# A change to a kernel

A Trainium2 kernel in Tile. Each change is traced through the code before it is run; then its result is given, and at the end why.

## The inputs

The reference program's inputs, by name, type and shape:

~~~text
x: float32 [3327, 1024]
adj: float32 [3327, 3327]
L0_gnn_adj_scaling_factor: float32 []
L0_gnn_weight: float32 [1024, 1024]
L0_gnn_wgt_alpha: float32 []
L0_gnn_act_alpha: float32 []
L0_gnn_act_alpha2: float32 []
L1_gnn_W: float32 [8, 1024, 64]
L1_gnn_a1: float32 [8, 64]
L1_gnn_a2: float32 [8, 64]
L1_gnn_W1: float32 [256, 512]
L1_gnn_b1: float32 [256]
L1_gnn_W2: float32 [256, 256]
L1_gnn_b2: float32 [256]
L1_gnn_W3: float32 [512, 256]
L1_gnn_b3: float32 [512]
L1_gnn_W4: float32 [1024, 512]
L1_gnn_b4: float32 [1024]
~~~

## The kernel

This version passes the check below.

~~~python
from contextlib import ExitStack
import concourse.bass as bass
import concourse.tile as tile
from concourse import mybir
from concourse._compat import with_exitstack
from concourse.masks import make_identity
F32 = mybir.dt.float32
BF16 = mybir.dt.bfloat16
AF = mybir.ActivationFunctionType
ALU = mybir.AluOpType
AX = mybir.AxisListType
PSUM = bass.MemoryType.PSUM
DRAM = bass.MemoryType.DRAM
P = 128
N = 3327
T = (N + P - 1) // P
NP = T * P
F = 1024
KF = F // P
FC = F // 512
NH = 8
HD = 64
EMB = NH * HD
HG = 4
D1, D2, D3 = 256, 256, 512
EPS = 1e-5
SLOPE = 0.2
NEG = -(2.0**53)
LOWEST = -3.0e38
ROUND = 12582912.0
QA = 15.0
QW = 7.0
def rows_of(t):
    return min(P, N - t * P)
@with_exitstack
def two_layer_kernel(
    ctx: ExitStack,
    tc: tile.TileContext,
    x: bass.AP,
    adj: bass.AP,
    adj_t: bass.AP,
    asf: bass.AP,
    w0: bass.AP,
    wgt_alpha: bass.AP,
    act_alpha: bass.AP,
    act_alpha2: bass.AP,
    w_heads: bass.AP,
    a1: bass.AP,
    a2: bass.AP,
    w1t: bass.AP,
    b1: bass.AP,
    w2t: bass.AP,
    b2: bass.AP,
    w3t: bass.AP,
    b3: bass.AP,
    w4t: bass.AP,
    b4: bass.AP,
    out: bass.AP,
):
    nc = tc.nc
    const = ctx.enter_context(tc.tile_pool(name="const", bufs=1))
    dram = ctx.enter_context(tc.tile_pool(name="dram", bufs=1, space=DRAM))
    small = ctx.enter_context(tc.tile_pool(name="small", bufs=4))
    ident = const.tile([P, P], F32, name="ident")
    make_identity(nc, ident)
    ident_b = const.tile([P, P], BF16, name="ident_b")
    nc.vector.tensor_copy(ident_b, ident)
    ones = const.tile([P, P], F32, name="ones")
    nc.gpsimd.memset(ones, 1.0)
    x1_d = dram.tile([N, F], F32, name="x1_d")
    wh_d = dram.tile([N, EMB], F32, name="wh_d")
    enc_d = dram.tile([N, EMB], F32, name="enc_d")
    src_all = const.tile([P, T, NH], F32, name="src_all")
    dst_all = const.tile([P, T, NH], F32, name="dst_all")
    def scalar(ap, name):
        t = const.tile([P, 1], F32, name=name)
        nc.sync.dma_start(t, ap.rearrange("(o d) -> o d", o=1).to_broadcast([P, 1]))
        return t
    def reciprocal(t, name):
        r = const.tile([P, 1], F32, name=name)
        nc.vector.reciprocal(r, t)
        return r
    def scaled(t, c, name):
        r = const.tile([P, 1], F32, name=name)
        nc.vector.tensor_scalar(r, t, c, None, ALU.mult)
        return r
    asf_t = scalar(asf, "asf_t")
    wa_t = scalar(wgt_alpha, "wa_t")
    aa_t = scalar(act_alpha, "aa_t")
    aa2_t = scalar(act_alpha2, "aa2_t")
    r_asf = reciprocal(asf_t, "r_asf")
    r_wa = reciprocal(wa_t, "r_wa")
    r_aa = reciprocal(aa_t, "r_aa")
    r_aa2 = reciprocal(aa2_t, "r_aa2")
    act_delta = scaled(aa_t, 1.0 / QA, "act_delta")
    wgt_delta = scaled(wa_t, 1.0 / QW, "wgt_delta")
    sup_delta = scaled(aa2_t, 1.0 / QA, "sup_delta")
    def inverse_std(var, n, eps, tag):
        v = small.tile([P, 1], F32, tag=f"{tag}v", name=f"{tag}v")
        nc.vector.tensor_scalar(v[:n], var, eps, None, ALU.add)
        s = small.tile([P, 1], F32, tag=f"{tag}s", name=f"{tag}s")
        nc.scalar.activation(s[:n], v[:n], AF.Sqrt)
        r = small.tile([P, 1], F32, tag=f"{tag}r", name=f"{tag}r")
        nc.vector.reciprocal(r[:n], s[:n])
        q = small.tile([P, 1], F32, tag=f"{tag}q", name=f"{tag}q")
        nc.vector.scalar_tensor_tensor(q[:n], v[:n], r[:n], s[:n], ALU.mult, ALU.add)
        nc.vector.tensor_scalar(q[:n], q[:n], 0.5, None, ALU.mult)
        nc.vector.reciprocal(r[:n], q[:n])
        return r
    def normalised(dst, src, n):
        stats = small.tile([P, FC, 6], F32, tag="stats", name="stats")
        for c in range(FC):
            nc.vector.bn_stats(stats[:n, c, :], src[:n, c * 512 : (c + 1) * 512])
        mv = small.tile([P, 2], F32, tag="mv", name="mv")
        nc.vector.bn_aggr(mv[:n], stats[:n].rearrange("p c s -> p (c s)"))
        r = inverse_std(mv[:n, 1:2], n, EPS, "ln")
        nc.vector.tensor_scalar(dst[:n], src[:n], mv[:n, 0:1], r[:n], ALU.subtract, ALU.mult)
    with tc.tile_pool(name="supp", bufs=1) as supp:
        s_int = supp.tile([P, T, F], F32, name="s_int")
        with tc.tile_pool(name="wq", bufs=1) as wqp, tc.tile_pool(
            name="s1", bufs=2
        ) as s1, tc.tile_pool(name="s1_tp", bufs=2, space=PSUM) as tp_ps, tc.tile_pool(
            name="s1_mm", bufs=2, space=PSUM
        ) as mm_ps:
            w = wqp.tile([P, KF, F], F32, name="w")
            for k in range(KF):
                nc.sync.dma_start(w[:, k, :], w0[k * P : (k + 1) * P, :])
            w_int = wqp.tile([P, KF, F], BF16, name="w_int")
            def total(parts, tag):
                col = small.tile([P, 1], F32, tag=f"{tag}c", name=f"{tag}c")
                nc.vector.tensor_reduce(col, parts, AX.X, ALU.add)
                ps = mm_ps.tile([P, F], F32, tag="mm", name=f"{tag}p")
                nc.tensor.matmul(ps[:, 0:1], ones, col, start=True, stop=True)
                return ps[:, 0:1]
            sums = small.tile([P, KF], F32, name="sums")
            nc.vector.tensor_reduce(sums, w, AX.X, ALU.add)
            mean = small.tile([P, 1], F32, name="mean")
            nc.vector.tensor_scalar(mean, total(sums, "wm"), 1.0 / (F * F), None, ALU.mult)
            squares = small.tile([P, KF], F32, name="squares")
            for k in range(KF):
                nc.vector.tensor_scalar(w[:, k, :], w[:, k, :], mean, None, ALU.subtract)
                sq = s1.tile([P, F], F32, tag="ws", name="sq")
                nc.scalar.activation(sq, w[:, k, :], AF.Square, accum_out=squares[:, k : k + 1])
            var = small.tile([P, 1], F32, name="var")
            nc.vector.tensor_scalar(var, total(squares, "wv"), 1.0 / (F * F - 1), None, ALU.mult)
            r_std = inverse_std(var, P, 0.0, "w")
            for k in range(KF):
                wk = w[:, k, :]
                nc.vector.tensor_scalar(wk, wk, r_std, r_wa, ALU.mult, ALU.mult)
                nc.vector.tensor_scalar(wk, wk, 1.0, -1.0, ALU.min, ALU.max)
                nc.vector.tensor_scalar(wk, wk, QW, ROUND, ALU.mult, ALU.add)
                nc.scalar.activation(w_int[:, k, :], wk, AF.Copy, bias=-ROUND)
            for t in range(T):
                n = rows_of(t)
                xt = s1.tile([P, F], F32, name="xt", bufs=3)
                nc.sync.dma_start(xt[:n], x[t * P : t * P + n, :])
                normalised(xt, xt, n)
                nc.vector.tensor_scalar(xt[:n], xt[:n], 0.0, r_aa[:n], ALU.max, ALU.mult)
                nc.vector.tensor_scalar(xt[:n], xt[:n], 1.0, QA, ALU.min, ALU.mult)
                xq = s1.tile([P, F], BF16, name="xq")
                nc.vector.tensor_scalar(xq[:n], xt[:n], ROUND, -ROUND, ALU.add, ALU.add)
                tp = tp_ps.tile([P, KF, P], BF16, name="tp")
                for k in range(KF):
                    nc.tensor.transpose(tp[:, k, :n], xq[:n, k * P : (k + 1) * P], ident_b[:n, :n])
                xqt = s1.tile([P, KF, P], BF16, name="xqt")
                nc.scalar.copy(xqt[:, :, :n], tp[:, :, :n])
                mm = mm_ps.tile([P, F], F32, tag="mm", name="mm")
                for c in range(FC):
                    for k in range(KF):
                        nc.tensor.matmul(
                            mm[:n, c * 512 : (c + 1) * 512],
                            xqt[:, k, :n],
                            w_int[:, k, c * 512 : (c + 1) * 512],
                            start=(k == 0),
                            stop=(k == KF - 1),
                        )
                st = s_int[:n, t, :]
                nc.scalar.activation(st, mm[:n], AF.Copy, scale=act_delta[:n])
                nc.vector.tensor_scalar(st, st, wgt_delta[:n], 0.0, ALU.mult, ALU.max)
                nc.vector.tensor_scalar(st, st, r_aa2[:n], 1.0, ALU.mult, ALU.min)
                nc.vector.tensor_scalar(st, st, QA, ROUND, ALU.mult, ALU.add)
                nc.scalar.activation(st, st, AF.Copy, bias=-ROUND)
        with tc.tile_pool(name="wh", bufs=1) as whp, tc.tile_pool(
            name="at", bufs=2
        ) as atp, tc.tile_pool(name="s2", bufs=2) as s2, tc.tile_pool(
            name="s2_mm", bufs=2, space=PSUM
        ) as mm_ps, tc.tile_pool(name="s2_tp", bufs=2, space=PSUM) as tp_ps, tc.tile_pool(
            name="s2_wh", bufs=2, space=PSUM
        ) as wh_ps:
            whead = whp.tile([P, KF, EMB], F32, name="whead")
            nc.sync.dma_start(whead, w_heads.rearrange("(k p) e -> p k e", p=P))
            a1_t = whp.tile([P, EMB], F32, name="a1_t")
            nc.sync.dma_start(a1_t, a1.partition_broadcast(P))
            a2_t = whp.tile([P, EMB], F32, name="a2_t")
            nc.sync.dma_start(a2_t, a2.partition_broadcast(P))
            def heads(t, h):
                n = rows_of(t)
                ht = s2.tile([P, KF, P], F32, name="ht", bufs=1)
                for g in range(KF // 4):
                    tp = tp_ps.tile([P, 4, P], F32, name="tp2")
                    for q in range(4):
                        k = 4 * g + q
                        nc.tensor.transpose(tp[:, q, :n], h[:n, k * P : (k + 1) * P], ident[:n, :n])
                    nc.scalar.activation(ht[:, 4 * g : 4 * g + 4, :n], tp[:, :, :n], AF.Relu)
                whm = wh_ps.tile([P, EMB], F32, name="whm")
                for k in range(KF):
                    nc.tensor.matmul(
                        whm[:n], ht[:, k, :n], whead[:, k, :], start=(k == 0), stop=(k == KF - 1)
                    )
                wht = s2.tile([P, EMB], F32, name="wht")
                nc.scalar.copy(wht[:n], whm[:n])
                nc.gpsimd.dma_start(wh_d[t * P : t * P + n, :], wht[:n])
                for a_t, e_all in ((a1_t, src_all), (a2_t, dst_all)):
                    prod = s2.tile([P, EMB], F32, name="prod")
                    nc.vector.tensor_tensor(prod[:n], wht[:n], a_t[:n], ALU.mult)
                    nc.vector.tensor_reduce(
                        e_all[:n, t, :], prod[:n].rearrange("p (h d) -> p h d", d=HD), AX.X, ALU.add
                    )
            before = None
            for t in range(T):
                n = rows_of(t)
                at = atp.tile([P, T, P], F32, name="at")
                nc.sync.dma_start(at, adj_t[t])
                xt = s2.tile([P, F], F32, name="xt2")
                nc.sync.dma_start(xt[:n], x[t * P : t * P + n, :])
                mm = mm_ps.tile([P, F], F32, name="mm2")
                for j in range(T):
                    m = rows_of(j)
                    for c in range(FC):
                        nc.tensor.matmul(
                            mm[:n, c * 512 : (c + 1) * 512],
                            at[:m, j, :n],
                            s_int[:m, j, c * 512 : (c + 1) * 512],
                            start=(j == 0),
                            stop=(j == T - 1),
                        )
                y = s2.tile([P, F], F32, name="y")
                nc.scalar.activation(y[:n], mm[:n], AF.Copy, scale=r_asf[:n])
                nc.vector.tensor_scalar(y[:n], y[:n], asf_t[:n], sup_delta[:n], ALU.mult, ALU.mult)
                nc.vector.tensor_tensor(xt[:n], xt[:n], y[:n], ALU.add)
                nc.gpsimd.dma_start(x1_d[t * P : t * P + n, :], xt[:n])
                normalised(y, xt, n)
                if before is not None:
                    heads(*before)
                before = (t, y)
            heads(*before)
    with tc.tile_pool(name="rows", bufs=1) as rowp, tc.tile_pool(
        name="whg", bufs=1
    ) as whgp, tc.tile_pool(name="adjp", bufs=2) as adjp, tc.tile_pool(
        name="zp", bufs=3
    ) as zp, tc.tile_pool(name="ptp", bufs=4) as ptp, tc.tile_pool(
        name="s3", bufs=2
    ) as s3, tc.tile_pool(name="s3_tp", bufs=4, space=PSUM) as tp_ps, tc.tile_pool(
        name="s3_h", bufs=2, space=PSUM
    ) as h_ps:
        chunks = [range(c, min(c + 4, T)) for c in range(0, T, 4)]
        ones_row = const.tile([P, T, HG], F32, name="ones_row")
        nc.gpsimd.memset(ones_row, 1.0)
        def head_rows(g):
            dst = rowp.tile([P, HG, NP], F32, name="dst")
            for t in range(T):
                n = rows_of(t)
                diag = s3.tile([P, HG, P], F32, name="diag")
                for h in range(HG):
                    e = dst_all[:n, t, g * HG + h : g * HG + h + 1]
                    nc.vector.tensor_scalar(diag[:n, h, :], ident[:n], e, None, ALU.mult)
                ps = tp_ps.tile([P, HG, P], F32, tag="tp", name="dst_ps")
                nc.tensor.matmul(ps, ones[:n], diag[:n], start=True, stop=True)
                nc.scalar.copy(dst[:, :, t * P : (t + 1) * P], ps)
            return dst
        def head_features(g):
            whg = whgp.tile([P, T, HG, HD + 1], F32, name="whg")
            cols = slice(g * HG * HD, (g + 1) * HG * HD)
            nc.vector.memset(whg[:, T - 1], 0.0)
            for h in range(HG):
                c = slice(g * HG * HD + h * HD, g * HG * HD + (h + 1) * HD)
                nc.sync.dma_start(
                    whg[:, : T - 1, h, :HD],
                    wh_d[: (T - 1) * P, c].rearrange("(t p) d -> p t d", p=P),
                )
            n = rows_of(T - 1)
            nc.sync.dma_start(
                whg[:n, T - 1, :, :HD],
                wh_d[(T - 1) * P :, cols].rearrange("p (h d) -> p h d", d=HD),
            )
            nc.vector.tensor_copy(whg[:, : T - 1, :, HD], ones_row[:, : T - 1])
            nc.vector.tensor_copy(whg[:n, T - 1, :, HD], ones_row[:n, T - 1])
            return whg
        def softmax(t, g, h, mask, dst):
            n = rows_of(t)
            src = src_all[:n, t, g * HG + h : g * HG + h + 1]
            z = zp.tile([P, NP], F32, name="z")
            top = small.tile([P, 1], F32, name="top")
            nc.vector.tensor_tensor_reduce(
                z[:n], mask[:n], dst[:n, h, :], 1.0, LOWEST, ALU.add, ALU.max, top[:n]
            )
            low = small.tile([P, 1], F32, name="low")
            nc.vector.tensor_scalar(low[:n], top[:n], src, -1.0, ALU.add, ALU.mult)
            nc.vector.scalar_tensor_tensor(low[:n], low[:n], SLOPE, low[:n], ALU.mult, ALU.min)
            nc.scalar.activation(z[:n], z[:n], AF.Identity, bias=src)
            nc.vector.scalar_tensor_tensor(z[:n], z[:n], SLOPE, z[:n], ALU.mult, ALU.max)
            nc.scalar.activation(z[:n], z[:n], AF.Exp, bias=low[:n])
            return z
        def finish(t, g, hp):
            n = rows_of(t)
            rs = small.tile([P, HG, 1], F32, name="rs")
            nc.vector.reciprocal(rs[:n], hp[:n, :, HD : HD + 1])
            ht = s3.tile([P, HG, HD], F32, name="ht3")
            for h in range(HG):
                nc.vector.tensor_scalar(ht[:n, h], hp[:n, h, :HD], rs[:n, h], None, ALU.mult)
            ex = s3.tile([P, HG, HD], F32, name="ex")
            nc.vector.tensor_scalar(ex[:n], ht[:n], 0.0, None, ALU.min)
            nc.scalar.activation(ex[:n], ex[:n], AF.Exp)
            nc.vector.scalar_tensor_tensor(ht[:n], ex[:n], -1.0, ht[:n], ALU.add, ALU.max)
            nc.gpsimd.dma_start(
                enc_d[t * P : t * P + n, g * HG * HD : (g + 1) * HG * HD],
                ht[:n].rearrange("p h d -> p (h d)"),
            )
        for g in range(NH // HG):
            dst = head_rows(g)
            whg = head_features(g)
            waiting = []
            def weigh(t, h, chunk, pt, hp):
                n = rows_of(t)
                for q, j in enumerate(chunk):
                    nc.tensor.matmul(
                        hp[:n, h, :],
                        pt[:, q, :n],
                        whg[:, j, h, :],
                        start=(j == 0),
                        stop=(j == T - 1),
                    )
                if h == HG - 1 and chunk[-1] == T - 1:
                    finish(t, g, hp)
            for t in range(T):
                n = rows_of(t)
                mask = adjp.tile([P, NP], F32, name="mask")
                nc.sync.dma_start(mask[:n], adj[t * P : t * P + n, :])
                nc.vector.tensor_scalar(mask[:n], mask[:n], 0.0, NEG, ALU.is_le, ALU.mult)
                hp = h_ps.tile([P, HG, HD + 1], F32, name="hp")
                for h in range(HG):
                    z = softmax(t, g, h, mask, dst)
                    for i, chunk in enumerate(chunks):
                        m = len(chunk)
                        tp = tp_ps.tile([P, 4, P], F32, tag="tp", name="tp3")
                        for q, j in enumerate(chunk):
                            nc.tensor.transpose(
                                tp[:, q, :n], z[:n, j * P : (j + 1) * P], ident[:n, :n]
                            )
                        pt = ptp.tile([P, 4, P], F32, name="pt")
                        if i % 2:
                            nc.vector.tensor_copy(pt[:, :m, :n], tp[:, :m, :n])
                        else:
                            nc.scalar.copy(pt[:, :m, :n], tp[:, :m, :n])
                        waiting.append((t, h, chunk, pt, hp))
                        if len(waiting) > 2:
                            weigh(*waiting.pop(0))
            for step in waiting:
                weigh(*step)
    with tc.tile_pool(name="mw", bufs=1) as mw, tc.tile_pool(name="s4", bufs=2) as s4, tc.tile_pool(
        name="s4_ps", bufs=4, space=PSUM
    ) as ps_p, tc.tile_pool(name="s4_o", bufs=2, space=PSUM) as o_ps:
        def weight(ap, k, m, name):
            wt = mw.tile([P, k, m], F32, name=name)
            nc.sync.dma_start(wt, ap.rearrange("(k p) m -> p k m", p=P))
            return wt
        def bias(ap, m, name):
            bt = mw.tile([P, m], F32, name=name)
            with nc.allow_non_contiguous_dma(reason="a bias of a few hundred elements"):
                nc.sync.dma_start(bt, ap.rearrange("(m p) -> p m", p=P))
            return bt
        w1, bb1 = weight(w1t, EMB // P, D1, "w1"), bias(b1, D1 // P, "bb1")
        w2, bb2 = weight(w2t, D1 // P, D2, "w2"), bias(b2, D2 // P, "bb2")
        w3, bb3 = weight(w3t, D2 // P, D3, "w3"), bias(b3, D3 // P, "bb3")
        w4 = weight(w4t, D3 // P, F, "w4")
        bb4 = mw.tile([P, F], F32, name="bb4")
        nc.sync.dma_start(bb4, b4.partition_broadcast(P))
        def dense(xt, k_n, wt, bt, m_n, cols, tag):
            yt = s4.tile([P, m_n, 512], F32, tag=tag, name=tag)
            for m in range(m_n):
                ps = ps_p.tile([P, 512], F32, tag="ps", name=f"{tag}_ps")
                for k in range(k_n):
                    nc.tensor.matmul(
                        ps[:, :cols],
                        wt[:, k, m * P : (m + 1) * P],
                        xt[:, k, :cols],
                        start=(k == 0),
                        stop=(k == k_n - 1),
                    )
                nc.scalar.activation(
                    yt[:, m, :cols], ps[:, :cols], AF.Relu, bias=bt[:, m : m + 1]
                )
            return yt
        for t0 in range(0, T, 4):
            tiles = range(t0, min(t0 + 4, T))
            cols = sum(rows_of(t) for t in tiles)
            enc = s4.tile([P, 4, EMB], F32, name="enc")
            x1 = s4.tile([P, 4, F], F32, name="x1")
            for q, t in enumerate(tiles):
                n = rows_of(t)
                nc.sync.dma_start(enc[:n, q, :], enc_d[t * P : t * P + n, :])
                nc.sync.dma_start(x1[:n, q, :], x1_d[t * P : t * P + n, :])
            enct = s4.tile([P, EMB // P, 512], F32, name="enct")
            for k in range(EMB // P):
                tp = ps_p.tile([P, 512], F32, tag="ps", name="tp4")
                for q, t in enumerate(tiles):
                    n = rows_of(t)
                    nc.tensor.transpose(
                        tp[:, q * P : q * P + n], enc[:n, q, k * P : (k + 1) * P], ident[:n, :n]
                    )
                nc.vector.tensor_copy(enct[:, k, :cols], tp[:, :cols])
            h1 = dense(enct, EMB // P, w1, bb1, D1 // P, cols, "h1")
            h2 = dense(h1, D1 // P, w2, bb2, D2 // P, cols, "h2")
            h3 = dense(h2, D2 // P, w3, bb3, D3 // P, cols, "h3")
            for q, t in enumerate(tiles):
                n = rows_of(t)
                ps = o_ps.tile([P, F], F32, name="o")
                for c in range(FC):
                    for k in range(D3 // P):
                        nc.tensor.matmul(
                            ps[:n, c * 512 : (c + 1) * 512],
                            h3[:, k, q * P : q * P + n],
                            w4[:, k, c * 512 : (c + 1) * 512],
                            start=(k == 0),
                            stop=(k == D3 // P - 1),
                        )
                yo = s4.tile([P, F], F32, name="yo")
                nc.vector.tensor_tensor(yo[:n], ps[:n], bb4[:n], ALU.add)
                nc.vector.tensor_tensor(yo[:n], yo[:n], x1[:n, q, :], ALU.add)
                nc.gpsimd.dma_start(out[t * P : t * P + n, :], yo[:n])
def kernel(**inputs):
    import numpy as np
    import concourse.bacc as bacc
    from concourse.bass_utils import run_bass_kernel_spmd
    a = {name: np.asarray(v) for name, v in inputs.items()}
    adj_t = np.pad(a["adj"].T, ((0, NP - N), (0, NP - N)))
    given = {
        "x": a["x"],
        "adj": np.pad(a["adj"], ((0, 0), (0, NP - N))),
        "adj_t": adj_t.reshape(T, P, T, P).transpose(2, 1, 0, 3),
        "asf": a["L0_gnn_adj_scaling_factor"].reshape(1),
        "w0": a["L0_gnn_weight"],
        "wgt_alpha": a["L0_gnn_wgt_alpha"].reshape(1),
        "act_alpha": a["L0_gnn_act_alpha"].reshape(1),
        "act_alpha2": a["L0_gnn_act_alpha2"].reshape(1),
        "w_heads": a["L1_gnn_W"].transpose(1, 0, 2).reshape(F, EMB),
        "a1": a["L1_gnn_a1"].reshape(EMB),
        "a2": a["L1_gnn_a2"].reshape(EMB),
        "w1t": a["L1_gnn_W1"].T,
        "b1": a["L1_gnn_b1"],
        "w2t": a["L1_gnn_W2"].T,
        "b2": a["L1_gnn_b2"],
        "w3t": a["L1_gnn_W3"].T,
        "b3": a["L1_gnn_b3"],
        "w4t": a["L1_gnn_W4"].T,
        "b4": a["L1_gnn_b4"],
    }
    nc = bacc.Bacc("TRN2", target_bir_lowering=False, num_devices=1)
    arrays, args = {}, []
    for name, v in given.items():
        v = np.ascontiguousarray(v)
        arrays[f"in_{name}"] = v
        args.append(
            nc.dram_tensor(f"in_{name}", v.shape, mybir.dt.from_np(v.dtype), kind="ExternalInput").ap()
        )
    args.append(nc.dram_tensor("out_0", (N, F), F32, kind="ExternalOutput").ap())
    with tile.TileContext(nc) as tc:
        two_layer_kernel(tc, *args)
    return run_bass_kernel_spmd(nc, [arrays], core_ids=[0]).results[0]["out_0"]
~~~

## The check

Each version is built for the chip and then run in the instruction-level simulator with its race detector on. The run must end, and the outputs must be finite and agree with the reference within bounds. A version can fail by a data race, a semaphore race, a deadlock, NaN or inf, wrong values, a read of memory that it has not written, or a refusal by the build. The simulator fills memory that was never written with NaN and refuses most reads of bytes that still belong to an earlier tile. Tile gives a tile its slot at its first write; tiles of one tag take their slots in the order in which the code first writes them, while other ready work may be reordered; a deadlock over slots is found when the kernel is built.

## Change 1, to the kernel above

~~~diff
--- before.py
+++ after.py
@@ -6,6 +6,8 @@
 from concourse.masks import make_identity
 F32 = mybir.dt.float32
 BF16 = mybir.dt.bfloat16
+F32R = mybir.dt.float32r
+U8 = mybir.dt.uint8
 AF = mybir.ActivationFunctionType
 ALU = mybir.AluOpType
 AX = mybir.AxisListType
@@ -15,21 +17,23 @@
 N = 3327
 T = (N + P - 1) // P
 NP = T * P
+TH = T // 2
 F = 1024
 KF = F // P
 FC = F // 512
 NH = 8
 HD = 64
 EMB = NH * HD
-HG = 4
+HC = HD + 1
+HW = 4 * HC
+NPAIR = NH // 2
 D1, D2, D3 = 256, 256, 512
 EPS = 1e-5
 SLOPE = 0.2
-NEG = -(2.0**53)
-LOWEST = -3.0e38
 ROUND = 12582912.0
 QA = 15.0
 QW = 7.0
+SUBS = [range(0, 7), range(7, 13), range(13, 20), range(20, 26)]
 def rows_of(t):
     return min(P, N - t * P)
 @with_exitstack
@@ -68,10 +72,13 @@
     ones = const.tile([P, P], F32, name="ones")
     nc.gpsimd.memset(ones, 1.0)
     x1_d = dram.tile([N, F], F32, name="x1_d")
-    wh_d = dram.tile([N, EMB], F32, name="wh_d")
+    mask_d = dram.tile([T, P, T, P], U8, name="mask_d")
+    feat_d = dram.tile([NH, T, P, HW], F32, name="feat_d")
+    dsum_d = dram.tile([NPAIR, T, P, HW], F32, name="dsum_d")
+    src_d = dram.tile([NH, NP], F32, name="src_d")
     enc_d = dram.tile([N, EMB], F32, name="enc_d")
-    src_all = const.tile([P, T, NH], F32, name="src_all")
-    dst_all = const.tile([P, T, NH], F32, name="dst_all")
+    ndst = const.tile([P, T, NH], F32, name="ndst")
+    ratio = const.tile([P, T, NH], F32, name="ratio")
     def scalar(ap, name):
         t = const.tile([P, 1], F32, name=name)
         nc.sync.dma_start(t, ap.rearrange("(o d) -> o d", o=1).to_broadcast([P, 1]))
@@ -197,7 +204,7 @@
                 n = rows_of(t)
                 ht = s2.tile([P, KF, P], F32, name="ht", bufs=1)
                 for g in range(KF // 4):
-                    tp = tp_ps.tile([P, 4, P], F32, name="tp2")
+                    tp = tp_ps.tile([P, 4, P], F32, tag="tp2", name="tp2")
                     for q in range(4):
                         k = 4 * g + q
                         nc.tensor.transpose(tp[:, q, :n], h[:n, k * P : (k + 1) * P], ident[:n, :n])
@@ -209,18 +216,58 @@
                     )
                 wht = s2.tile([P, EMB], F32, name="wht")
                 nc.scalar.copy(wht[:n], whm[:n])
-                nc.gpsimd.dma_start(wh_d[t * P : t * P + n, :], wht[:n])
-                for a_t, e_all in ((a1_t, src_all), (a2_t, dst_all)):
-                    prod = s2.tile([P, EMB], F32, name="prod")
+                src = small.tile([P, NH], F32, name="src")
+                if n < P:
+                    nc.vector.memset(src, 0.0)
+                dst = small.tile([P, NH], F32, name="dst")
+                for a_t, e in ((a1_t, src), (a2_t, dst)):
+                    prod = s2.tile([P, EMB], F32, name="prod", bufs=1)
                     nc.vector.tensor_tensor(prod[:n], wht[:n], a_t[:n], ALU.mult)
                     nc.vector.tensor_reduce(
-                        e_all[:n, t, :], prod[:n].rearrange("p (h d) -> p h d", d=HD), AX.X, ALU.add
-                    )
+                        e[:n], prod[:n].rearrange("p (h d) -> p h d", d=HD), AX.X, ALU.add
+                    )
+                nc.vector.tensor_scalar(ndst[:n, t], dst[:n], -1.0, None, ALU.mult)
+                nc.scalar.activation(ratio[:n, t], src[:n], AF.Exp, scale=1.0 - SLOPE)
+                sp = tp_ps.tile([P, 4, P], F32, tag="tp2", name="sp")
+                nc.tensor.transpose(sp[:NH, 0, :], src, ident)
+                srct = s2.tile([NH, P], F32, name="srct")
+                nc.scalar.copy(srct, sp[:NH, 0, :])
+                nc.gpsimd.dma_start(src_d[:, t * P : (t + 1) * P], srct)
+                ft = s2.tile([P, NH, 2, HC], F32, name="ft", bufs=1)
+                wh3 = wht.rearrange("p (h d) -> p h d", d=HD)
+                for q, slope in enumerate((1.0, SLOPE)):
+                    nc.scalar.activation(ft[:n, :, q, HD], dst[:n], AF.Exp, scale=slope)
+                    nc.vector.tensor_tensor(
+                        ft[:n, :, q, :HD],
+                        wh3[:n],
+                        ft[:n, :, q, HD:].to_broadcast([n, NH, HD]),
+                        ALU.mult,
+                    )
+                fw = s2.tile([P, NH, 2, 2 * HC], F32R, name="fw", bufs=1)
+                f2 = ft.rearrange("p h q c -> p h (q c)")
+                nc.scalar.copy(fw[:n, :, 0], f2[:n])
+                nc.vector.tensor_tensor(fw[:n, :, 1], f2[:n], fw[:n, :, 0].bitcast(F32), ALU.subtract)
+                dw = s2.tile([P, NPAIR, 2, 2, HC], F32R, name="dw", bufs=1)
+                for q in range(2):
+                    nc.scalar.copy(
+                        dw[:n, :, q],
+                        fw[:n, :, q, HC:].bitcast(F32).rearrange("p (g e) c -> p g e c", e=2),
+                    )
+                nc.gpsimd.dma_start(
+                    feat_d[:, t, :n].rearrange("h p c -> p h c"), fw[:n].rearrange("p h q c -> p h (q c)")
+                )
+                nc.gpsimd.dma_start(
+                    dsum_d[:, t, :n].rearrange("g p c -> p g c"),
+                    dw[:n].bitcast(F32).rearrange("p g q e c -> p g (q e c)"),
+                )
             before = None
             for t in range(T):
                 n = rows_of(t)
                 at = atp.tile([P, T, P], F32, name="at")
                 nc.sync.dma_start(at, adj_t[t])
+                mk = s2.tile([P, T, P], U8, name="mk")
+                nc.gpsimd.tensor_scalar(mk, at, 0.0, None, ALU.is_gt)
+                nc.gpsimd.dma_start(mask_d[t], mk)
                 xt = s2.tile([P, F], F32, name="xt2")
                 nc.sync.dma_start(xt[:n], x[t * P : t * P + n, :])
                 mm = mm_ps.tile([P, F], F32, name="mm2")
@@ -244,119 +291,128 @@
                     heads(*before)
                 before = (t, y)
             heads(*before)
-    with tc.tile_pool(name="rows", bufs=1) as rowp, tc.tile_pool(
-        name="whg", bufs=1
-    ) as whgp, tc.tile_pool(name="adjp", bufs=2) as adjp, tc.tile_pool(
-        name="zp", bufs=3
-    ) as zp, tc.tile_pool(name="ptp", bufs=4) as ptp, tc.tile_pool(
-        name="s3", bufs=2
-    ) as s3, tc.tile_pool(name="s3_tp", bufs=4, space=PSUM) as tp_ps, tc.tile_pool(
-        name="s3_h", bufs=2, space=PSUM
-    ) as h_ps:
-        chunks = [range(c, min(c + 4, T)) for c in range(0, T, 4)]
-        ones_row = const.tile([P, T, HG], F32, name="ones_row")
-        nc.gpsimd.memset(ones_row, 1.0)
-        def head_rows(g):
-            dst = rowp.tile([P, HG, NP], F32, name="dst")
-            for t in range(T):
-                n = rows_of(t)
-                diag = s3.tile([P, HG, P], F32, name="diag")
-                for h in range(HG):
-                    e = dst_all[:n, t, g * HG + h : g * HG + h + 1]
-                    nc.vector.tensor_scalar(diag[:n, h, :], ident[:n], e, None, ALU.mult)
-                ps = tp_ps.tile([P, HG, P], F32, tag="tp", name="dst_ps")
-                nc.tensor.matmul(ps, ones[:n], diag[:n], start=True, stop=True)
-                nc.scalar.copy(dst[:, :, t * P : (t + 1) * P], ps)
-            return dst
-        def head_features(g):
-            whg = whgp.tile([P, T, HG, HD + 1], F32, name="whg")
-            cols = slice(g * HG * HD, (g + 1) * HG * HD)
-            nc.vector.memset(whg[:, T - 1], 0.0)
-            for h in range(HG):
-                c = slice(g * HG * HD + h * HD, g * HG * HD + (h + 1) * HD)
-                nc.sync.dma_start(
-                    whg[:, : T - 1, h, :HD],
-                    wh_d[: (T - 1) * P, c].rearrange("(t p) d -> p t d", p=P),
+    with tc.tile_pool(name="mask", bufs=1) as maskp, tc.tile_pool(
+        name="fw", bufs=3
+    ) as fwp, tc.tile_pool(name="mf", bufs=2) as mfp, tc.tile_pool(name="md", bufs=2) as mdp, tc.tile_pool(
+        name="sel", bufs=4
+    ) as selp, tc.tile_pool(name="s3", bufs=1) as s3, tc.tile_pool(
+        name="s3_acc", bufs=7, space=PSUM
+    ) as acc_ps, tc.tile_pool(name="s3_m", bufs=1, space=PSUM) as m_ps:
+        def features(ap):
+            f = fwp.tile([P, T, HW], F32R, tag="f", name="f")
+            last = rows_of(T - 1)
+            nc.sync.dma_start(f[:, : T - 1].bitcast(F32), ap[: T - 1].rearrange("t p c -> p t c"))
+            nc.sync.dma_start(f[:last, T - 1].bitcast(F32), ap[T - 1, :last])
+            return f
+        def all_edges(g, blocks, masks):
+            dw = features(dsum_d[g])
+            parts = mdp.tile([P, len(blocks), 2, 2 * HC], F32, tag="parts", name="parts", bufs=1)
+            md = mdp.tile([P, len(blocks), 2 * HC], F32, tag="md", name="md")
+            state = {}
+            def step(i, j):
+                if j % TH == 0:
+                    state["mf"] = mfp.tile([P, TH, P], F32R, tag="mf", name="mf")
+                    nc.scalar.copy(state["mf"], masks[i][:, j : j + TH, :])
+                if j == 0:
+                    state["ps"] = m_ps.tile([P, 2, 2 * HC], F32, tag="mps", name="mps")
+                m = rows_of(j)
+                nc.tensor.matmul(
+                    state["ps"].rearrange("p q c -> p (q c)"),
+                    state["mf"][:m, j % TH, :],
+                    dw[:m, j, :],
+                    start=(j == 0),
+                    stop=(j == T - 1),
                 )
-            n = rows_of(T - 1)
+                if j == T - 1:
+                    nc.scalar.copy(parts[:, i], state["ps"])
+                    if i == len(blocks) - 1:
+                        nc.vector.tensor_tensor(md, parts[:, :, 0], parts[:, :, 1], ALU.add)
+            steps = [(lambda i=i, j=j: step(i, j)) for i in range(len(blocks)) for j in range(T)]
+            return md, steps
+        def attend(h, f, sub, mask, md):
+            nb = len(sub)
+            lo_i = sub[0] * P
+            srow = s3.tile([P, 7, P], F32, tag="srow", name="srow", bufs=2)
             nc.sync.dma_start(
-                whg[:n, T - 1, :, :HD],
-                wh_d[(T - 1) * P :, cols].rearrange("p (h d) -> p h d", d=HD),
+                srow[:, :nb].rearrange("p b i -> p (b i)"),
+                src_d[h, lo_i : lo_i + nb * P].partition_broadcast(P),
             )
-            nc.vector.tensor_copy(whg[:, : T - 1, :, HD], ones_row[:, : T - 1])
-            nc.vector.tensor_copy(whg[:n, T - 1, :, HD], ones_row[:n, T - 1])
-            return whg
-        def softmax(t, g, h, mask, dst):
-            n = rows_of(t)
-            src = src_all[:n, t, g * HG + h : g * HG + h + 1]
-            z = zp.tile([P, NP], F32, name="z")
-            top = small.tile([P, 1], F32, name="top")
-            nc.vector.tensor_tensor_reduce(
-                z[:n], mask[:n], dst[:n, h, :], 1.0, LOWEST, ALU.add, ALU.max, top[:n]
+            accs = [acc_ps.tile([P, HW], F32, tag="acc", name="acc") for _ in sub]
+            for j in range(T):
+                m = rows_of(j)
+                sel = selp.tile([P, 7, P], F32R, tag="sel", name="sel")
+                nc.vector.scalar_tensor_tensor(
+                    sel[:m, :nb],
+                    srow[:m, :nb],
+                    ndst[:m, j, h : h + 1],
+                    mask[:m, :, j, :],
+                    ALU.is_gt,
+                    ALU.mult,
+                )
+                for b in range(nb):
+                    nc.tensor.matmul(
+                        accs[b], sel[:m, b, :], f[:m, j, :], start=(j == 0), stop=(j == T - 1)
+                    )
+                yield
+            xs = s3.tile([P, 7, 2, 2 * HC], F32, tag="xs", name="xs")
+            for b in range(nb):
+                nc.scalar.copy(xs[:, b], accs[b].rearrange("p (q c) -> p q c", q=2))
+            su = s3.tile([P, 7, 2, HC], F32, tag="su", name="su", bufs=2)
+            s2d = su.rearrange("p b q c -> p b (q c)")
+            nc.vector.tensor_tensor(s2d[:, :nb], xs[:, :nb, 0], xs[:, :nb, 1], ALU.add)
+            up, dn = su[:, :nb, 0], su[:, :nb, 1]
+            rt = ratio[:, sub[0] : sub[0] + nb, h : h + 1]
+            nc.vector.tensor_tensor(up, up, rt.to_broadcast([P, nb, HC]), ALU.mult)
+            nc.vector.tensor_tensor(dn, md, dn, ALU.subtract)
+            nc.vector.tensor_tensor(up, up, dn, ALU.add)
+            rs = small.tile([P, 7, 1], F32, tag="rs", name="rs")
+            nc.vector.reciprocal(rs[:, :nb], up[:, :, HD:])
+            ht = s3.tile([P, 7, HD], F32, tag="ht3", name="ht3", bufs=2)
+            nc.vector.tensor_tensor(
+                ht[:, :nb], up[:, :, :HD], rs[:, :nb].to_broadcast([P, nb, HD]), ALU.mult
             )
-            low = small.tile([P, 1], F32, name="low")
-            nc.vector.tensor_scalar(low[:n], top[:n], src, -1.0, ALU.add, ALU.mult)
-            nc.vector.scalar_tensor_tensor(low[:n], low[:n], SLOPE, low[:n], ALU.mult, ALU.min)
-            nc.scalar.activation(z[:n], z[:n], AF.Identity, bias=src)
-            nc.vector.scalar_tensor_tensor(z[:n], z[:n], SLOPE, z[:n], ALU.mult, ALU.max)
-            nc.scalar.activation(z[:n], z[:n], AF.Exp, bias=low[:n])
-            return z
-        def finish(t, g, hp):
-            n = rows_of(t)
-            rs = small.tile([P, HG, 1], F32, name="rs")
-            nc.vector.reciprocal(rs[:n], hp[:n, :, HD : HD + 1])
-            ht = s3.tile([P, HG, HD], F32, name="ht3")
-            for h in range(HG):
-                nc.vector.tensor_scalar(ht[:n, h], hp[:n, h, :HD], rs[:n, h], None, ALU.mult)
-            ex = s3.tile([P, HG, HD], F32, name="ex")
-            nc.vector.tensor_scalar(ex[:n], ht[:n], 0.0, None, ALU.min)
-            nc.scalar.activation(ex[:n], ex[:n], AF.Exp)
-            nc.vector.scalar_tensor_tensor(ht[:n], ex[:n], -1.0, ht[:n], ALU.add, ALU.max)
+            ex = s3.tile([P, 7, HD], F32, tag="ex", name="ex")
+            nc.vector.tensor_scalar(ex[:, :nb], ht[:, :nb], 0.0, None, ALU.min)
+            nc.scalar.activation(ex[:, :nb], ex[:, :nb], AF.Exp)
+            nc.vector.scalar_tensor_tensor(ht[:, :nb], ex[:, :nb], -1.0, ht[:, :nb], ALU.add, ALU.max)
+            full = nb if sub[-1] < T - 1 else nb - 1
+            cols = slice(h * HD, (h + 1) * HD)
             nc.gpsimd.dma_start(
-                enc_d[t * P : t * P + n, g * HG * HD : (g + 1) * HG * HD],
-                ht[:n].rearrange("p h d -> p (h d)"),
+                enc_d[lo_i : lo_i + full * P, cols].rearrange("(b p) d -> p b d", p=P), ht[:, :full]
             )
-        for g in range(NH // HG):
-            dst = head_rows(g)
-            whg = head_features(g)
-            waiting = []
-            def weigh(t, h, chunk, pt, hp):
-                n = rows_of(t)
-                for q, j in enumerate(chunk):
-                    nc.tensor.matmul(
-                        hp[:n, h, :],
-                        pt[:, q, :n],
-                        whg[:, j, h, :],
-                        start=(j == 0),
-                        stop=(j == T - 1),
-                    )
-                if h == HG - 1 and chunk[-1] == T - 1:
-                    finish(t, g, hp)
-            for t in range(T):
-                n = rows_of(t)
-                mask = adjp.tile([P, NP], F32, name="mask")
-                nc.sync.dma_start(mask[:n], adj[t * P : t * P + n, :])
-                nc.vector.tensor_scalar(mask[:n], mask[:n], 0.0, NEG, ALU.is_le, ALU.mult)
-                hp = h_ps.tile([P, HG, HD + 1], F32, name="hp")
-                for h in range(HG):
-                    z = softmax(t, g, h, mask, dst)
-                    for i, chunk in enumerate(chunks):
-                        m = len(chunk)
-                        tp = tp_ps.tile([P, 4, P], F32, tag="tp", name="tp3")
-                        for q, j in enumerate(chunk):
-                            nc.tensor.transpose(
-                                tp[:, q, :n], z[:n, j * P : (j + 1) * P], ident[:n, :n]
-                            )
-                        pt = ptp.tile([P, 4, P], F32, name="pt")
-                        if i % 2:
-                            nc.vector.tensor_copy(pt[:, :m, :n], tp[:, :m, :n])
-                        else:
-                            nc.scalar.copy(pt[:, :m, :n], tp[:, :m, :n])
-                        waiting.append((t, h, chunk, pt, hp))
-                        if len(waiting) > 2:
-                            weigh(*waiting.pop(0))
-            for step in waiting:
-                weigh(*step)
+            if full < nb:
+                n = rows_of(T - 1)
+                nc.gpsimd.dma_start(enc_d[lo_i + full * P :, cols], ht[:n, full])
+        for c in range(2):
+            subs = SUBS[2 * c : 2 * c + 2]
+            blocks = [t for sub in subs for t in sub]
+            first = blocks[0]
+            masks = []
+            for sub in subs:
+                mask = maskp.tile([P, len(sub), T, P], U8, tag=f"mask{len(sub)}", name="mask")
+                for b, t in enumerate(sub):
+                    nc.sync.dma_start(mask[:, b], mask_d[t])
+                masks.append(mask)
+            by_block = [mask[:, b] for mask, sub in zip(masks, subs) for b in range(len(sub))]
+            md, steps = all_edges(0, blocks, by_block)
+            for step in steps:
+                step()
+            for g in range(NPAIR):
+                after = all_edges(g + 1, blocks, by_block) if g + 1 < NPAIR else (None, [])
+                pending = list(after[1])
+                n_steps, done, taken = 2 * 2 * T, 0, 0
+                for e in range(2):
+                    h = 2 * g + e
+                    f = features(feat_d[h])
+                    for sub, mask in zip(subs, masks):
+                        r = slice(sub[0] - first, sub[0] - first + len(sub))
+                        for _ in attend(h, f, sub, mask, md[:, r, e * HC : (e + 1) * HC]):
+                            done += 1
+                            upto = len(pending) * done // n_steps
+                            for step in pending[taken:upto]:
+                                step()
+                            taken = upto
+                md = after[0]
     with tc.tile_pool(name="mw", bufs=1) as mw, tc.tile_pool(name="s4", bufs=2) as s4, tc.tile_pool(
         name="s4_ps", bufs=4, space=PSUM
     ) as ps_p, tc.tile_pool(name="s4_o", bufs=2, space=PSUM) as o_ps:
~~~

### Trace

1. Hunks in order.
- Constants: `F32R`, `U8`, `TH = 13`, `HC = 65`, `HW = 260`, `NPAIR = 4`, `SUBS` of sizes 7, 6, 7, 6.
- DRAM tiles `mask_d`, `feat_d`, `dsum_d`, `src_d` replace `wh_d`; `ndst`, `ratio` ([P, 26, 8]) replace `src_all`, `dst_all`.
- `tp2` gets an explicit tag, shared with the new `sp`.
- `heads`: new `src`, `dst`, `srct`, `ft`, `fw`, `dw`; writes `ndst`, `ratio`, `src_d`, `feat_d`, `dsum_d`.
- Stage-2 loop: `mk` (U8) from `at` on GpSimd, stored to `mask_d[t]`.
- Stage 3 rewritten: `features`, `all_edges`, `attend`; PSUM pools `s3_acc` (7) and `s3_m` (1).

2. Sizes. N = 3327, T = 26, `rows_of(25)` = 3327 − 3200 = 127. Partition 127 of block 25 is the only padding row.

3. SBUF in stage 2, bytes per partition.
- `s_int` 26×1024×4 = 106496; `whead`, `a1_t`, `a2_t` 20480; `at` 2×13312 = 26624.
- `s2`: `ht` 4096, `wht` 4096, `prod` 2048, `srct` 1024, `ft` 4160, `fw` 8320, `dw` 4160, `mk` 6656, `xt2` 8192, `y` 8192; sum 50944.
- `const`: `ident` 512, `ident_b` 256, `ones` 512, `ndst` and `ratio` 1664, eleven scalars at 32 = 352; sum 3296.
- Subtotal 207840. `small` at four slots per tag and 32-byte padding adds about 3300, giving about 211100.
The Trainium skill, SBUF — State Buffer, gives about 208 KiB usable. The margin is about 1.7 KiB, so it fits if the padding is as assumed.

4. PSUM. Stage 2: `mm2` 2×2 banks, `tp2` 2, `whm` 2, total 8; `sp` reuses the `tp2` slots. Stage 3: `acc` is 260×4 = 1040 bytes, one bank each, 7 banks, plus one for `mps`, total 8. Each accumulation group owns its bank, and 260 columns is under 512.

5. SBUF in stage 3 (`supp` closed). Masks 7×3328 + 6×3328 = 43264; `f` 3×27040 = 81120; `mf` 2×6656 = 13312; `parts` 13520; `md` 2×6760 = 13520; `sel` 4×3584 = 14336; `srow` 7168, `xs` 7280, `su` 7280, `ht3` 3584, `ex` 1792. Sum 206176. With `const` 3296 and `small` about 3400, the total is about 212900, within roughly 100 bytes of the limit of about 212,800. The exact padding of the small tiles is not printed, so this stays open as a possible refusal.

6. Writes in `heads(25, …)`, n = 127. `src` gets `nc.vector.memset(src, 0.0)` under `if n < P`, so the full `transpose(sp[:NH, 0, :], src, ident)` reads written bytes, and `src_d` is filled for all 3328 columns. `dst` is read only as `dst[:n]`. `ndst[:n, t]` and `ratio[:n, t]` are written on partitions 0..126 only. `feat_d[:, t, :n]` and `dsum_d[:, t, :n]` leave row 127 unwritten; `features` loads `ap[T - 1, :last]`, and the matmuls read `f[:m, j, :]` and `dw[:m, j, :]` with m = 127 at j = 25. That suspicion closes.

7. Operand legality. The `feat_d` store has an F32R source and an F32 destination. The Trainium skill, DMA: Bandwidth & Descriptors, says a float32r source is read as float32, and the DMA is on GpSimd anyway, where casts are allowed. The loads in `features` use `.bitcast(F32)` on the sync queue, so no cast occurs. These leave F32R matmul operands filled through an F32 view; whether the build objects, the Trainium skill does not say. `mk` is computed on GpSimd from SBUF to SBUF with no PSUM operand. `scalar_tensor_tensor` for `sel` takes two SBUF inputs and a pointer scalar, all starting at partition 0.

8. Mask meaning. `adj_t[t][p, j, i]` equals adj[tP+i, jP+p], so `mk[p, j, i]` has source node j·P+p on partitions and target i in the free dim. It is the `lhsT` that `step` and `attend` need. For t = 25, i = 127 the padding is 0, so that target row has no edges. All of `at` is loaded, so all of `mk` is written.

9. Arithmetic. For s+d > 0 the weight is e^s·e^d, otherwise e^{0.2s}·e^{0.2d}. Dividing by e^{0.2s} gives `ratio` = e^{0.8s} on the upper part. `srow > ndst` is s > −d. `md − dn` gives the lower edges. The high and low parts are summed by `xs[:, :nb, 0] + xs[:, :nb, 1]`, and `md[:, r, e*HC:(e+1)*HC]` picks head 2g+e. The formula holds for real rows. The max subtraction is gone, and overflow depends on input sizes that are not printed.

10. Slots of tag `f` (3). Order of first writes: dsum0, dsum1, feat0, feat1, dsum2, feat2, feat3, dsum3, and so on.
- feat1 needs a free slot: dsum0 finished before g = 0, so it is free.
- dsum2 is issued at the top of g = 1: feat0 is done, and dsum1's steps end at `done` = 104, where `upto` = 338×104//104 = 338 takes them all.
- feat2 takes the slot of dsum1 or feat1; feat3 takes the other.
No cycle appears. `md` has two slots: the current one is read while the next is written at the last step. `parts` has one slot and is released after the `md` add. `acc`: sub of 7 then sub of 6; the `xs` copies free the banks before the next group, and they depend on nothing later. Masks for c = 1 wait for the last reads of the c = 0 masks of the same tag. The slot order completes.

11. Reads of `ndst`. `ndst[:m, j, h : h + 1]` uses m = `rows_of(j)`, so partition 127 of block 25 is not touched.

12. Reads of `ratio`. `rt = ratio[:, sub[0] : sub[0] + nb, h : h + 1]` takes all 128 partitions. Who writes `ratio[127, 25, h]`? The only writer is `nc.scalar.activation(ratio[:n, t], src[:n], AF.Exp, ...)` with n = 127; no memset of `ratio` exists. For c = 0, blocks 0..12 are full; for c = 1, sub `range(13, 20)` is full. For sub `range(20, 26)`, h = 0, `tensor_tensor(up, up, rt.to_broadcast(...), ALU.mult)` reads `ratio[127, 25, 0]`, which was never written. This occurs on every schedule.

13. What follows on that row. `up[127, 5]` is 0 from the empty mask, and times NaN fill it would give NaN; then `reciprocal(rs[:, :nb], up[:, :, HD:])` would meet a zero denominator even with a written `ratio`. The store `ht[:n, full]` drops partition 127, so `enc_d` and `out` stay finite. `ratio` lives in `const`, which holds no earlier tile, so the bytes are NaN fill rather than another tile's data. The unwritten read comes first.

14. Weighing. The build could refuse first on space (step 5) or on F32R operands (step 7), but neither is shown by the printed lines. The certain defect is the read of unwritten `ratio[127, 25]` in step 12, followed by NaN on the padded row in step 13. Since the read of never-written memory is the first event in that chain, the version is expected to fail there, with NaN on the way as the next most likely report.

Verdict before the run: it reads memory that it has not written, or goes out of bounds (chance of passing: 14 in 100).

### Result

The version read memory that it had not written, or went out of bounds.

~~~text
RuntimeError: Attempt to read data for sbuf tensor ratio_79 (id: 10) accessed memory that's partially uninitialized
~~~

## Trying a fix

Step 12 found it: the message's `ratio_79` is `ratio`, partially uninitialized at partition 127 of block 25, which the `:n` activation omits. `src` is already zero there, so exponentiate all its rows. Step 13's zero denominator on that row is the same slip and needs a floor before the reciprocal.

~~~diff
--- before.py
+++ after.py
@@ -228,5 +228,5 @@
                     )
                 nc.vector.tensor_scalar(ndst[:n, t], dst[:n], -1.0, None, ALU.mult)
-                nc.scalar.activation(ratio[:n, t], src[:n], AF.Exp, scale=1.0 - SLOPE)
+                nc.scalar.activation(ratio[:, t], src, AF.Exp, scale=1.0 - SLOPE)
                 sp = tp_ps.tile([P, 4, P], F32, tag="tp2", name="sp")
                 nc.tensor.transpose(sp[:NH, 0, :], src, ident)
@@ -367,5 +367,6 @@
             nc.vector.tensor_tensor(up, up, dn, ALU.add)
             rs = small.tile([P, 7, 1], F32, tag="rs", name="rs")
-            nc.vector.reciprocal(rs[:, :nb], up[:, :, HD:])
+            nc.vector.tensor_scalar(rs[:, :nb], up[:, :, HD:], 1e-30, None, ALU.max)
+            nc.vector.reciprocal(rs[:, :nb], rs[:, :nb])
             ht = s3.tile([P, 7, HD], F32, tag="ht3", name="ht3", bufs=2)
             nc.vector.tensor_tensor(
~~~

The padded row of `ratio` becomes exp(0) = 1, and its empty mask gives 0 times 1e30, which is 0. No tile is added, so space is unchanged. The floor should leave real rows alone unless a denominator is below 1e-30. What stays open is whether the rounded F32R splits and the unshifted exponentials keep the values within bounds, and the stages behind the first fault. Chance of passing: 85 in 100.

The patched version passed the check.

The run confirms that the whole patch passes, with finite outputs within bounds; it was not run on a chip. The `ratio` line cures the read. Of the floor, "is the same slip" claims too much: that row is written, and the floor was not tested alone. The floor adds one VectorE instruction per `attend`, and would turn a real target without edges into zeros instead of an invalid value.

## Why change 1 failed

The rule comes from the message: a VectorE read that covers any unwritten SBUF byte is refused, even where its result is dropped. Before the change `finish` and `softmax` worked on one row block at a time and sliced with `[:n]`, so partition 127 of block 25 stayed out of their reads. Where `weigh` did read that partition, in `whg[:, j, h, :]`, the memset of `whg[:, T - 1]` had written it.

By the code, only the checker objects: everything after the read is elementwise per partition, so `enc_d` would be unharmed on a chip.

The trace in hindsight. The forecast was right, and step 12 decided it. The run reached stage 3, so the build accepted the space totals and the F32R operands of step 7, and step 10's slot order built without deadlock. Steps 3 and 5 overcounted `small`. At the 32-byte padding they assume, its 19 tags (18 at 32 bytes, `stats` at 64) with four slots each take 2560 bytes, not 3300 or 3400. Stage 2 then totals about 210400 and stage 3 about 212100, so the margin in step 5 is about 700 bytes, not 100 bytes. The zero denominator of step 13 gives no infinity in the patched version, which floors it at 1e-30. That version also keeps the form without max subtraction, so step 9's overflow doubt did not lead to a failure on the check's inputs.

To carry over. When a rewrite batches several row blocks into one full-partition instruction, compare each operand's read range with its writer's `[:n]` slice on the short last block. A zero denominator on a written padded row is a separate question: here the patch floors it before the reciprocal.
